# A change to a kernel

A Trainium2 kernel in raw Bass. Each change is traced through the code before it is run; then its result is given, and at the end why.

## The inputs

From the reference program:

~~~python
kernel_name = 'mk_adj_preln_d2_adj_512_130db9'
_drawn_inputs = setup_inputs
def setup_inputs(seed: int = 0):
    np.random.seed(seed)
    _w = jnp.asarray
    def _rec_inputs():
        import jax
        import jax.numpy as jnp
        _gk = jax.random.key(seed)
        x = 7.22e-05 + 1 * jax.random.normal(jax.random.fold_in(_gk, 1), (64, 256, 512), jnp.float32)
        _a = jax.random.bernoulli(jax.random.fold_in(_gk, 2), 0.125, (64, 256, 256))
        _a = jnp.logical_or(_a, jnp.swapaxes(_a, -1, -2))
        _a = jnp.logical_or(_a, jnp.eye(256, dtype=bool))
        _af = _a.astype(jnp.float32)
        _af = _af * jax.random.uniform(jax.random.fold_in(_gk, 3), (64, 256, 256), jnp.float32, 0.05, 1)
        adj = _af
        return x, adj
    x, adj = _rec_inputs()
    def _L0_gnn_setup():
        import jax, jax.numpy as jnp
        import numpy as np
        B, N, D = (8, 2048, 512)
        key = jax.random.key(seed)
        ks = jax.random.split(key, 8)
        scale = 0.5 / np.sqrt(D)
        x = jax.random.normal(ks[0], (B, N, D), dtype=jnp.float32)
        adj = jax.random.uniform(ks[1], (B, N, N), dtype=jnp.float32)
        Wq_w = jax.random.normal(ks[2], (D, D), dtype=jnp.float32) * scale
        Wk_w = jax.random.normal(ks[3], (D, D), dtype=jnp.float32) * scale
        Wv_w = jax.random.normal(ks[4], (D, D), dtype=jnp.float32) * scale
        Wq_b = jnp.zeros((D,), dtype=jnp.float32)
        Wk_b = jnp.zeros((D,), dtype=jnp.float32)
        Wv_b = jnp.zeros((D,), dtype=jnp.float32)
        return {'x': x, 'adj': adj, 'Wq_w': Wq_w, 'Wq_b': Wq_b, 'Wk_w': Wk_w, 'Wk_b': Wk_b, 'Wv_w': Wv_w, 'Wv_b': Wv_b}
    _L0_gnn_all = _L0_gnn_setup()
    _L0_gnn_in = {k: v for k, v in _L0_gnn_all.items() if k in ('Wq_w', 'Wq_b', 'Wk_w', 'Wk_b', 'Wv_w', 'Wv_b', )}
    del _L0_gnn_all
    def _L1_gnn_setup():
        import jax, jax.numpy as jnp
        import numpy as np
        EPS = 1e-06
        key = jax.random.key(seed)
        k1, k2, k3 = jax.random.split(key, 3)
        B, N, F, O = (8, 4096, 512, 512)
        x = jax.random.normal(k1, (B, N, F), dtype=jnp.float32)
        adj = jax.random.uniform(k2, (B, N, N), dtype=jnp.float32)
        W = jax.random.normal(k3, (O, 2 * F), dtype=jnp.float32) * (1.0 / np.sqrt(2 * F))
        return {'x': x, 'adj': adj, 'W': W}
    _L1_gnn_all = _L1_gnn_setup()
    _L1_gnn_in = {k: v for k, v in _L1_gnn_all.items() if k in ('W', )}
    del _L1_gnn_all
    return {
        "x": x,
        "adj": adj,
        "L0_gnn_Wq_w": _L0_gnn_in["Wq_w"],
        "L0_gnn_Wq_b": _L0_gnn_in["Wq_b"],
        "L0_gnn_Wk_w": _L0_gnn_in["Wk_w"],
        "L0_gnn_Wk_b": _L0_gnn_in["Wk_b"],
        "L0_gnn_Wv_w": _L0_gnn_in["Wv_w"],
        "L0_gnn_Wv_b": _L0_gnn_in["Wv_b"],
        "L1_gnn_W": _L1_gnn_in["W"],
    }
def setup_inputs(seed=0):
    import zlib
    import numpy as np
    out = dict(_drawn_inputs(seed))
    spreads = {'L0_gnn_Wq_b': (0.0, 0.1), 'L0_gnn_Wk_b': (0.0, 0.1), 'L0_gnn_Wv_b': (0.0, 0.1)}
    factors = {}
    for name, (base, spread) in spreads.items():
        noise = np.random.default_rng([zlib.crc32(name.encode()), seed]).standard_normal(out[name].shape)
        drawn = base * np.exp(spread * noise) if base else spread * noise
        out[name] = jnp.asarray(drawn.astype(out[name].dtype))
    for name, factor in factors.items():
        out[name] = (out[name] * factor).astype(out[name].dtype)
    return out
~~~

## The kernel

This version passes the check below. Parts that the changes do not touch are left out, as marked.

~~~python
from contextlib import ExitStack
import concourse.bass as bass
from concourse import mybir
F32 = mybir.dt.float32
F32R = mybir.dt.float32r
I32 = mybir.dt.int32
ALU = mybir.AluOpType
ACT = mybir.ActivationFunctionType
AX_X = mybir.AxisListType.X
P = 128
LN_EPS = 1e-5
DEG_EPS = 1e-6
Q = 32
A11, A12, S1, S3, S2, A22, S4 = range(1, 8)
B11, B21, T3, T1, T2, T4, B22 = range(1, 8)
PRODUCTS = (A11, A12, S1, S2, S3, A22, S4)
WEIGHTS = (B11, B21, T1, T2, T3, T4, B22)
ROUNDS = 2
# ... lines 19 to 25 stand in the diff
    return ROUNDS * p + r + 1
def gnn_layers(nc, x, x_t, adj, adj_t, wq, bq, wk, bk, wv_t, bv, w1_t, out):
    graphs, nodes, dim = x.shape
    G = 2
    PAIRS = graphs // G
    NT = nodes // P
    T = G * NT
    DT = dim // P
    N = T * P
    assert graphs % G == 0 and PAIRS >= 4 and NT == 2 and T == 4 and DT == 4 and dim == 512
    x_d = x.rearrange("(i g) (t p) d -> i p (g t) d", g=G, p=P)
    adj_d = adj.rearrange("(i g) (t p) j -> i p (g t) j", g=G, p=P)
    adjT_d = adj_t.rearrange("(i g) (t p) n -> i p (g t) n", g=G, p=P)
    out_d = out.rearrange("(i g) (t p) d -> i (g t) p d", g=G, p=P)
    turned_d = nc.dram_tensor("turned_store", (2, G, P // Q, Q, P // Q, DT * NT * Q), F32, kind="Internal").ap()
    n_d = nc.dram_tensor("n_store", (2, P, DT, dim), F32, kind="Internal").ap()
    t_d = nc.dram_tensor("t_store", (2, P, DT, dim), F32, kind="Internal").ap()
    with ExitStack() as ctx:
        def sb(name, shape, dt=F32):
            return ctx.enter_context(nc.sbuf_tensor(name, shape, dt))
        def sem(name):
            return ctx.enter_context(nc.semaphore(name))
# ... lines 48 to 50 left out
        mix_l = {m: sb(f"mix{m}_l", [P, 2, dim], F32R) for m in (B11, B21, T3, T4, B22)}
        mix_h[T1], mix_l[T1] = n_h[:, 0:2, :], n_l[:, 0:2, :]
        mix_h[T2], mix_l[T2] = n_h[:, 2:4, :], n_l[:, 2:4, :]
        hT_h, hT_l = sb("hT_h", [P, DT, N], F32R), sb("hT_l", [P, DT, N], F32R)
        with nc.sbuf_tensor("g_full", [P, 2, 2, N], F32) as g_full:
            wz_raw = (g_full[:, 0], g_full[:, 1])
            u2 = (g_full[:, 0, 1, :], g_full[:, 1, 1, :])
        g_h, g_l = sb("g_h", [P, 2, N], F32R), sb("g_l", [P, 2, N], F32R)
        part_h = {A11: g_h[:, 0, :], A12: g_h[:, 1, :], S4: g_h[:, 0, :],
                  S1: hT_h[:, 0, :], S2: hT_h[:, 1, :], S3: hT_h[:, 2, :], A22: hT_h[:, 3, :]}
        part_l = {A11: g_l[:, 0, :], A12: g_l[:, 1, :], S4: g_l[:, 0, :],
                  S1: hT_l[:, 0, :], S2: hT_l[:, 1, :], S3: hT_l[:, 2, :], A22: hT_l[:, 3, :]}
        kz_h, kz_l = sb("kz_h", [P, 4, 512], F32R), sb("kz_l", [P, 4, 512], F32R)
        v_h, v_l = sb("v_h", [P, T, dim], F32R), sb("v_l", [P, T, dim], F32R)
        w_h, w_l = sb("w_h", [P, G, NT, nodes], F32R), sb("w_l", [P, G, NT, nodes], F32R)
        at_h, at_l = sb("at_h", [P, T, nodes], F32R), sb("at_l", [P, T, nodes], F32R)
        x_in = sb("x_in", [P, T, dim])
        xb = sb("xb", [P, T, dim])
        x1 = sb("x1", [P, T, dim])
# ... lines 70 to 80 stand in the diff
        turned = sb("turned", [P, G, P // Q, DT, NT, Q])
        adj_last = blocks[:, :, :, :, :].rearrange("p j c t b -> p (j c t b)").rearrange("p (t n) -> p t n", n=nodes)
        turned_w = turned[:, :, :, :, :, :].rearrange("p g i c t b -> p (g i c t b)").rearrange("p (t o) -> p t o", o=dim)
        wh_raw = (x1[:, 0:2, :], x1[:, 2:4, :])
        mix_raw = {B11: wz_raw[0], B21: wz_raw[1], B22: wh_raw[1], T3: wb_parts, T1: wh_raw[0], T2: wh_raw[1], T4: wz_raw[1]}
        at_w = tuple(a[:, :, :].rearrange("p t n -> p (t n)").rearrange("p (k o) -> p k o", o=dim) for a in (at_h, at_l))
        ident = sb("ident", [P, P])
        diagonal = sb("diagonal", [P, P], I32)
        ones = sb("ones", [P, 2], F32R)
        minus_half = sb("minus_half", [P, NT])
        bv_b = sb("bv_b", [P, dim])
        u_b = sb("u_b", [P, dim])
        bq_c, bk_c = sb("bq_c", [P, DT]), sb("bk_c", [P, DT])
        kp_bias = sb("kp_bias", [P, DT])
        bqk = sb("bqk", [P, 1])
        key_bias = sb("key_bias", [P, T])
        stats = [sb(f"stats{n}", [P, T, 6]) for n in range(2)]
        mean_var = [sb(f"mean_var{n}", [P, T, 2]) for n in range(2)]
        var_eps = [sb(f"var_eps{n}", [P, T]) for n in range(2)]
# ... lines 100 to 102 left out
        deg, deg_inv = sb("deg", [P, T]), sb("deg_inv", [P, T])
        sums, sum_inv = sb("sums", [P, T]), sb("sum_inv", [P, T])
        bank = [ctx.enter_context(nc.psum_tensor(f"bank{b}", [P, 512], F32)) for b in range(8)]
# ... lines 106 to 116 left out
        mixed, mix_high, mix_split = sem("mixed"), sem("mix_high"), sem("mix_split")
# ... lines 118 to 120 left out
        h_stored, g_stored = [sem(f"h_stored{g}") for g in range(G)], [sem(f"g_stored{g}") for g in range(G)]
        h_moved, g_moved = [sem(f"h_moved{g}") for g in range(G)], [sem(f"g_moved{g}") for g in range(G)]
# ... lines 123 to 138 left out
        p0_copied, u2_copied, u3_copied = sem("p0_copied"), sem("u2_copied"), sem("u3_copied")
        ha1_done, ha0_done = sem("ha1_done"), sem("ha0_done")
        z_high, z_split = sem("z_high"), sem("z_split")
# ... lines 142 to 147 stand in the diff
        az_psum, y_done, x2_done = sem("az_psum"), sem("y_done"), sem("x2_done")
        def steps(engine, first_step, step, last_step, final_step):
            first_step()
            step(1)
            with engine.Fori(2, PAIRS - 1) as i:
                step(i)
            last_step(PAIRS - 1)
            final_step(PAIRS)
        def is_first(i):
            return isinstance(i, int) and i == 1
# ... lines 158 to 160 left out
            return transposed[:, :, t * P:(t + 1) * P].rearrange("p c (i b) -> p c i b", b=Q)
        def quarter(g, k):
# ... lines 163 to 168 stand in the diff
        def part_source(j, m):
            return {A11: quarter(0, 0), A12: quarter(0, 1), A22: quarter(1, 1), S3: quarter(1, 0)}.get(m, staged(j))
        def part_blocks(part):
            return part.rearrange("p (k i b) -> p i k b", i=P // Q, b=Q)
        def split_w(engine, i, g):
            engine.wait_ge(w_high, G * i + g + 1)
# ... lines 175 to 180 stand in the diff
            def load_x(i):
                sp.dma_start(x_in[:, :, :], x_d[i]).then_inc(x_loaded, 16)
# ... lines 183 to 192 left out
            def move_g(j, with_t=True):
                for g in range(G):
# ... lines 195 to 201 left out
            def store_t(k, done):
                sp.wait_ge(mix_split, done)
# ... lines 204 to 209 left out
            def load_n(j, p):
                half = slice(2 * (p - 2), 2 * (p - 1))
                sp.wait_ge(p_psum, PER_PAIR * j + products_done(p, 1))
# ... lines 213 to 219 stand in the diff
                    sp.wait_ge(x2_done, T * j + t + 1)
                    sp.dma_start(out_d[j, t], src[:, t, :]).then_inc(out_stored[t], 16)
            for o in range(DT):
                rows = slice(o * P, (o + 1) * P)
                sp.dma_start(x1[:, o, :], wq[rows]).then_inc(wqk_loaded[o], 16)
                sp.dma_start(xb[:, o, :], wk[rows]).then_inc(wqk_loaded[o], 16)
# ... lines 226 to 230 left out
            sp.dma_start(bv_b[:, :], bv.rearrange("(a d) -> a d", a=1).to_broadcast([P, dim])).then_inc(bv_loaded, 16)
            load_adjT(0)
            sp.dma_start(turned_w, wv_t.rearrange("(t p) o -> p t o", p=P)).then_inc(wv_loaded, 16)
            for k in range(2):
                sp.dma_start(wz_raw[k], w1_t[dim:2 * dim].rearrange("(t p) o -> p t o", p=P)[:, 2 * k:2 * k + 2, :]
# ... lines 236 to 238 left out
            sp.dma_start(x1[:, :, :], w1_t[0:dim].rearrange("(t p) o -> p t o", p=P)).then_inc(wh_loaded, 16)
            sp.wait_ge(xb_done, T)
            load_x(1)
            def first_step():
# ... lines 243 to 249 left out
                store_t(1, T2)
                load_adj(0)
# ... lines 252 to 256 left out
            def step(i):
# ... lines 258 to 260 left out
                if is_first(i):
# ... lines 262 to 266 left out
                load_n(j, 3)
                store_blocks(0, 1, h_turned, T * (i + 1), h_stored)
# ... lines 269 to 276 stand in the diff
                j = i - 1
                move_g(j)
# ... lines 279 to 284 left out
            for t in range(T):
                sp.wait_ge(out_stored[t], 16 * PAIRS)
        @block.gpsimd
        def _(pool):
# ... lines 289 to 296 left out
            def scale_and_shift(n, i, g):
                tiles = slice(NT * g, NT * g + NT)
                pool.wait_ge(moments_done[n], 2 * (G * i + g + 1))
                pool.tensor_tensor(rs[n][:, 0, tiles], var_eps[n][:, tiles], minus_half[:, :],
                                   ALU.pow).then_inc(rstd_done[n], 1)
                pool.wait_ge(rstd_done[n], 2 * (G * i + g) + 1)
                pool.tensor_tensor(half_rstd[n][:, tiles], rs[n][:, 0, tiles], minus_half[:, :],
                                   ALU.mult).then_inc(rstd_done[n], 1)
                pool.wait_ge(rstd_done[n], 2 * (G * i + g) + 2)
                pool.tensor_tensor(rs[n][:, 1, tiles], mean_sum[n][:, tiles], half_rstd[n][:, tiles],
                                   ALU.mult).then_inc(shift_done[n], 1)
            def add_bv(i, t):
                if t == 0:
                    pool.wait_ge(x_loaded, 16 * (i + 1))
                pool.tensor_tensor(xb[:, t, :], x_in[:, t, :], bv_b[:, :], ALU.add).then_inc(xb_done, 1)
# ... lines 312 to 315 left out
            def low_part(j, m):
                pool.wait_ge(part_high, 7 * j + m)
                pool.tensor_tensor(part_blocks(part_l[m]), part_source(j, m), part_blocks(part_h[m]).bitcast(F32),
                                   ALU.subtract).then_inc(part_split, 1)
            def low_mix(m):
                hi, lo = at_w if m in (T1, T2) else (mix_h[m][:, :, :], mix_l[m][:, :, :])
                pool.wait_ge(mix_high, m)
                pool.tensor_tensor(lo, mix_raw[m], hi.bitcast(F32), ALU.subtract).then_inc(mix_split, 1)
            def mix(dst, a, b):
# ... lines 325 to 332 stand in the diff
                                   ALU.subtract).then_inc(at_split, 1)
            def begin(i):
# ... lines 335 to 341 left out
            for g in range(G):
# ... lines 343 to 345 left out
            def first_step():
# ... lines 347 to 359 left out
                pool.wait_ge(b22_split, 1)
                mix(wh_raw[1], wh_raw[1], wh_raw[0])
# ... lines 362 to 367 stand in the diff
                    low_hT(1, t)
                low_at(0)
            def step(i):
# ... lines 371 to 374 left out
                low_part(j, A11)
                low_part(j, A12)
                scale_and_shift(0, i + 1, 1)
# ... lines 378 to 386 stand in the diff
            def last_step(i):
                j = i - 1
                begin(i)
                split_w(pool, i, 0)
# ... lines 391 to 396 stand in the diff
                scale_and_shift(1, i, 0)
                low_part(j, S4)
                scale_and_shift(1, i, 1)
            def final_step(i):
                j = i - 1
                low_part(j, A11)
                low_part(j, A12)
                for m in (S1, S3, S2):
                    low_part(j, m)
                low_at(j)
                low_part(j, A22)
                low_part(j, S4)
            steps(pool, first_step, step, last_step, final_step)
        @block.tensor
        def _(pe):
            def product(dst, terms, start=True, stop=True, more=False):
                for n, (lh, ll, rh, rl) in enumerate(terms):
# ... lines 414 to 416 left out
                    mm = pe.matmul(dst, ll, rh, start=False, stop=last, skip_group_check=more)
                return mm
            def turn_first(dt):
# ... lines 420 to 423 left out
                for t in range(T):
                    mm = pe.transpose(bank[TR_BANK + dt % 2][:, t * P:(t + 1) * P], h[:, t, dt * P:(dt + 1) * P], ident[:, :])
                mm.then_inc(first_psum, 1)
            for o in range(DT):
                pe.wait_ge(wqk_loaded[o], 32)
                for t in range(DT):
                    mm = pe.matmul(bank[t][:, :], xb[:, o, t * P:(t + 1) * P], x1[:, o, :],
                                   start=(o == 0), stop=(o == DT - 1))
                    if o == DT - 1:
                        mm.then_inc(setup_psum, 1)
# ... lines 434 to 439 left out
            pe.matmul(bank[5][:, :], ones_f, wb_parts[:, 0, :], start=True, stop=True).then_inc(setup_psum, 1)
            turn_first(2)
            turn_first(3)
            for t in range(DT):
                pe.matmul(bank[4][:, t:t + 1], wb_parts[:, 1, t * P:(t + 1) * P], ones_f[:, 0:1], start=True, stop=True)
            pe.matmul(bank[4][:, DT:DT + 1], ones_f, sums[:, 0:1], start=True, stop=True).then_inc(setup_psum, 1)
            pe.wait_ge(n_split, DT)
            def kp(i, dt):
                cols = slice(dt * P, (dt + 1) * P)
                product(bank[KP_BANK[dt]][:, :],
# ... lines 450 to 456 left out
            def all_kp(i):
                pe.wait_ge(hT_split, T * i)
# ... lines 459 to 469 stand in the diff
                for kt in range(NT):
                    keys = slice(g * nodes + kt * P, g * nodes + (kt + 1) * P)
                    dst = bank[SCORE_BANK[g]][:, kt * nodes:(kt + 1) * nodes]
# ... lines 473 to 479 left out
                    else:
                        mm = product(dst, terms)
                mm.then_inc(score_psum, 1)
            def v(i, t):
                if t >= 2:
                    pe.wait_ge(exp_done, NT * (G * i + t - 1))
                rows = slice(t * P, (t + 1) * P)
                product(bank[V_BANK[t]][:, :], [(hT_h[:, c, rows], hT_l[:, c, rows], wv_h[:, c, :], wv_l[:, c, :])
                                                for c in range(DT)]).then_inc(v_psum, 1)
# ... lines 489 to 496 stand in the diff
                if qt == 0:
                    pe.wait_ge(v_split, T * i + NT * (g + 1))
                    pe.wait_ge(w_split, G * i + g + 1)
                cols = slice(qt * P, (qt + 1) * P)
                product(bank[dst][:, :],
                        [(w_h[:, g, c, cols], w_l[:, g, c, cols], v_h[:, NT * g + c, :], v_l[:, NT * g + c, :])
                         for c in range(NT)]).then_inc(av_psum, 1)
            def strassen(j, p, r):
                part, weight = PRODUCTS[p], WEIGHTS[p]
                dst = {0: X_BANK, 1: Y_BANK, 2: Z_BANK, 3: X_BANK, 4: X_BANK, 5: X_BANK, 6: Z_BANK}[p][r]
                rows = [slice(c * ROUNDS * P + r * P, c * ROUNDS * P + (r + 1) * P) for c in range(2)]
                product(bank[dst][:, :],
                        [(part_h[part][:, rows[c]], part_l[part][:, rows[c]], mix_h[weight][:, c, :], mix_l[weight][:, c, :])
                         for c in range(2)], start=p < 3, more=p in (3, 4, 5, 6)).then_inc(p_psum, 1)
            def az(j, t, dst):
                g, it = divmod(t, NT)
                rows = slice(it * P, (it + 1) * P)
                product(bank[dst][:, :],
# ... lines 515 to 541 left out
            def step(i):
# ... lines 543 to 545 left out
                if is_first(i):
                    pe.wait_ge(mix_split, T2)
# ... lines 548 to 558 left out
                pe.wait_ge(part_split, 7 * j + S2)
                pe.wait_ge(t_loaded, 64 * (j + 1))
                pe.wait_ge(p0_copied, ROUNDS * j + 1)
                strassen(j, 3, 0)
                pe.wait_ge(p0_copied, ROUNDS * j + 2)
                strassen(j, 3, 1)
                pe.wait_ge(at_split, j + 1)
                pe.wait_ge(z_split, T * j + NT)
                pe.wait_ge(v_split, T * (i + 1))
                az(j, 0, AZ_BANK[0])
                pe.wait_ge(u2_copied, ROUNDS * j + 1)
                strassen(j, 4, 0)
# ... lines 571 to 576 stand in the diff
                pe.wait_ge(u3_copied, ROUNDS * j + 1)
                strassen(j, 5, 0)
                pe.wait_ge(u3_copied, ROUNDS * j + 2)
                strassen(j, 5, 1)
                pe.wait_ge(part_split, 7 * j + S4)
                pe.wait_ge(ha1_done, ROUNDS * j + 1)
                strassen(j, 6, 0)
                pe.wait_ge(ha1_done, ROUNDS * j + 2)
                strassen(j, 6, 1)
                pe.wait_ge(z_split, T * (j + 1))
# ... lines 587 to 594 stand in the diff
                pe.wait_ge(y_done, T * j + 2)
                av(i, 2, AV_BANK[2])
                pe.wait_ge(y_done, T * j + 3)
                av(i, 3, AV_BANK[3])
            def last_step(i):
# ... lines 600 to 608 stand in the diff
                pe.wait_ge(part_split, 7 * j + A12)
                pe.wait_ge(x1_done, T * i + 1)
                strassen(j, 1, 0)
                pe.wait_ge(sum_inv_done, i + 1)
# ... lines 613 to 618 left out
                pe.wait_ge(part_split, 7 * j + S2)
                pe.wait_ge(t_loaded, 64 * (j + 1))
                pe.wait_ge(p0_copied, ROUNDS * j + 1)
                strassen(j, 3, 0)
                pe.wait_ge(p0_copied, ROUNDS * j + 2)
                strassen(j, 3, 1)
                pe.wait_ge(at_split, j + 1)
                pe.wait_ge(z_split, T * j + NT)
                pe.wait_ge(x1_done, T * (i + 1))
                az(j, 0, LAST_AZ_BANK[0])
                pe.wait_ge(u2_copied, ROUNDS * j + 1)
                strassen(j, 4, 0)
                pe.wait_ge(u2_copied, ROUNDS * j + 2)
                strassen(j, 4, 1)
                az(j, 1, LAST_AZ_BANK[1])
                pe.wait_ge(part_split, 7 * j + A22)
                pe.wait_ge(u3_copied, ROUNDS * j + 1)
                strassen(j, 5, 0)
                pe.wait_ge(u3_copied, ROUNDS * j + 2)
                strassen(j, 5, 1)
                pe.wait_ge(part_split, 7 * j + S4)
                pe.wait_ge(ha1_done, ROUNDS * j + 1)
                strassen(j, 6, 0)
                pe.wait_ge(ha1_done, ROUNDS * j + 2)
                strassen(j, 6, 1)
                pe.wait_ge(z_split, T * (j + 1))
                pe.wait_ge(ha0_done, ROUNDS * j + 1)
                az(j, 2, LAST_AZ_BANK[2])
                pe.wait_ge(ha0_done, ROUNDS * j + 2)
                az(j, 3, LAST_AZ_BANK[3])
            def final_step(i):
# ... lines 650 to 657 left out
                pe.wait_ge(y_done, T * j - 1)
                strassen(j, 2, 0)
                pe.wait_ge(y_done, T * j)
                strassen(j, 2, 1)
                pe.wait_ge(part_split, 7 * j + S2)
                pe.wait_ge(p0_copied, ROUNDS * j + 1)
                strassen(j, 3, 0)
                pe.wait_ge(p0_copied, ROUNDS * j + 2)
                strassen(j, 3, 1)
                pe.wait_ge(at_split, j + 1)
                pe.wait_ge(z_split, T * j + NT)
                az(j, 0, AZ_BANK[0])
                pe.wait_ge(u2_copied, ROUNDS * j + 1)
                strassen(j, 4, 0)
                pe.wait_ge(u2_copied, ROUNDS * j + 2)
                strassen(j, 4, 1)
                az(j, 1, AZ_BANK[1])
                pe.wait_ge(part_split, 7 * j + A22)
                pe.wait_ge(u3_copied, ROUNDS * j + 1)
                strassen(j, 5, 0)
                pe.wait_ge(u3_copied, ROUNDS * j + 2)
                strassen(j, 5, 1)
                pe.wait_ge(part_split, 7 * j + S4)
                pe.wait_ge(ha1_done, ROUNDS * j + 1)
                strassen(j, 6, 0)
                pe.wait_ge(ha1_done, ROUNDS * j + 2)
                strassen(j, 6, 1)
                pe.wait_ge(z_split, T * (j + 1))
# ... lines 686 to 689 left out
        def _(act):
            def high(dst, src, full, count, done):
                act.wait_ge(full, count)
                nc.scalar.activation(dst, src, ACT.Copy).then_inc(done, 1)
            def relu_norm(n, src, i, t):
                if t % NT == 0:
                    act.wait_ge(shift_done[n], G * i + t // NT + 1)
                nc.scalar.activation(h[:, t, :], src[:, t, :], ACT.Relu, bias=rs[n][:, 1, t:t + 1],
                                     scale=rs[n][:, 0, t:t + 1]).then_inc(h_done[n], 1)
            def high_hT(i, t):
                if t % NT == 0:
                    act.wait_ge(h_moved[t // NT], 64 * i)
                nc.scalar.activation(by_blocks(hT_h, t), turned_tile(t), ACT.Copy).then_inc(hT_high, 1)
            def high_mix(m):
                dst = at_w[0] if m in (T1, T2) else mix_h[m][:, :, :]
                nc.scalar.activation(dst, mix_raw[m], ACT.Copy).then_inc(mix_high, 1)
            for t in range(T):
                relu_norm(0, x_in, 0, t)
            for t in range(DT):
                high(n_h[:, t, :], bank[t][:, :], setup_psum, t + 1, n_high)
            for dt in range(DT):
                high(hT_h[:, dt, :], bank[TR_BANK + dt % 2][:, :], first_psum, dt + 1, first_high)
# ... lines 712 to 715 left out
            def high_kp(i, dt):
                act.wait_ge(kp_psum, DT * i + dt + 1)
                nc.scalar.activation(kz_h[:, dt, :], bank[KP_BANK[dt]][:, :], ACT.Identity,
                                     bias=kp_bias[:, dt:dt + 1]).then_inc(kp_high, 1)
            def exp(i, g):
                act.wait_ge(score_psum, G * i + g + 1)
                for kt in range(NT):
                    nc.scalar.activation(w[:, g, kt, :], bank[SCORE_BANK[g]][:, kt * nodes:(kt + 1) * nodes], ACT.Exp,
                                         bias=key_bias[:, NT * g + kt:NT * g + kt + 1]).then_inc(exp_done, 1)
            def high_v(i, t):
                high(v_h[:, t, :], bank[V_BANK[t]][:, :], v_psum, T * i + t + 1, v_high)
            def high_w(i, g):
# ... lines 728 to 735 stand in the diff
                act.wait_ge(p_psum, PER_PAIR * j + products_done(0, r))
# ... lines 737 to 743 stand in the diff
            def high_z(j, t):
                g, r = divmod(t, NT)
                if g == 0:
                    high(kz_h[:, t, :], z_sum[r], z_summed, ROUNDS * j + r + 1, z_high)
                else:
                    high(kz_h[:, t, :], bank[X_BANK[r]][:, :], p_psum, PER_PAIR * j + products_done(5, r), z_high)
            def high_at(i):
                nc.scalar.activation(at_h[:, :, :], adjT[:, :, :], ACT.Copy).then_inc(at_high, 1)
            def first_step():
# ... lines 753 to 766 left out
                act.wait_ge(mix_split, T3)
                for g in range(G):
                    exp(0, g)
                act.wait_ge(mixed, 3)
                act.wait_ge(t_stored, 32)
                high_mix(T2)
# ... lines 773 to 778 stand in the diff
                act.wait_ge(mixed, 4)
                high_mix(T4)
# ... lines 781 to 786 left out
            def layer0(i):
# ... lines 788 to 802 left out
                if is_first(i):
                    act.wait_ge(mix_split, T4)
                else:
                    act.wait_ge(p_psum, PER_PAIR * j)
                    act.wait_ge(y_done, T * j - NT)
# ... lines 808 to 812 left out
            def step(i):
# ... lines 814 to 823 left out
                act.wait_ge(combined, 4 * j + 2)
                high_part(j, S3)
# ... lines 826 to 847 stand in the diff
                high_z(j, 3)
                act.wait_ge(p_psum, PER_PAIR * j + products_done(5, 1))
# ... lines 850 to 853 left out
                high_at(i)
            def last_step(i):
# ... lines 856 to 865 stand in the diff
                high_part(j, S3)
# ... lines 867 to 873 stand in the diff
                high_part(j, S4)
                high_z(j, 0)
                relu_norm(1, x_in, i, 0)
                relu_norm(1, x_in, i, 1)
                high_z(j, 1)
                relu_norm(1, x_in, i, 2)
# ... lines 880 to 886 stand in the diff
                high_z(j, 3)
            def final_step(i):
# ... lines 889 to 892 left out
                act.wait_ge(y_done, T * j - NT)
# ... lines 894 to 904 left out
                high_part(j, S2)
                high_z(j, 0)
                high_z(j, 1)
                high_part(j, A22)
                act.wait_ge(combined, 4 * j + 4)
# ... lines 910 to 916 stand in the diff
                high_z(j, 3)
            steps(act, first_step, step, last_step, final_step)
        @block.vector
        def _(dve):
# ... lines 921 to 940 left out
            def moments(n, i, g):
                tiles = slice(NT * g, NT * g + NT)
                dve.wait_ge(stats_done[n], T * i + NT * (g + 1))
                nc.vector.tensor_tensor(mean_sum[n][:, tiles], stats[n][:, tiles, 1], stats[n][:, tiles, 4],
                                        ALU.add).then_inc(moments_done[n], 1)
# ... lines 946 to 948 left out
                nc.vector.tensor_scalar(var_eps[n][:, tiles], mean_var[n][:, tiles, 1], LN_EPS, None,
                                        ALU.add).then_inc(moments_done[n], 1)
# ... lines 951 to 955 left out
            def degrees(i):
                dve.wait_ge(adj_loaded, 16 * (i + 1))
                nc.vector.tensor_reduce(deg[:, :], adj_last if is_last(i) else adj_in, AX_X, ALU.add).then_inc(deg_done, 1)
# ... lines 959 to 961 left out
                nc.vector.reciprocal(deg_inv[:, :], deg[:, :]).then_inc(deg_done, 1)
            def key_bias_of(i, t, ahead=True):
# ... lines 964 to 967 left out
                nc.vector.tensor_tensor_reduce(h[:, t, :], h[:, t, :], u_b[:, :], 1.0, bqk[:, 0:1],
                                               ALU.mult, ALU.add, key_bias[:, t:t + 1]).then_inc(key_bias_done, 1)
# ... lines 970 to 972 left out
            for o in range(DT):
                dve.wait_ge(wqk_loaded[o], 32)
                for k, (rows, bias) in enumerate(((xb, bq_c), (x1, bk_c))):
# ... lines 976 to 978 left out
                    else:
                        dve.wait_ge(parts_done, 2 * o - 1 + k)
                        nc.vector.scalar_tensor_tensor(out=wb_parts[:, k, :], in0=rows[:, o, :], scalar=bias[:, o:o + 1],
                                                       in1=wb_parts[:, k, :], op0=ALU.mult,
                                                       op1=ALU.add).then_inc(parts_done, 1)
# ... lines 984 to 991 left out
            nc.vector.tensor_copy(u_b[:, :], bank[5][:, :]).then_inc(u_done, 1)
            low(wv_l[:, :, :], turned_w, wv_h[:, :, :], wv_high, 1, wv_split)
            dve.wait_ge(setup_psum, DT + 2)
            nc.vector.tensor_copy(kp_bias[:, :], bank[4][:, 0:DT]).then_inc(bias_columns_done, 1)
            nc.vector.tensor_copy(bqk[:, :], bank[4][:, DT:DT + 1]).then_inc(bias_columns_done, 1)
            dve.wait_ge(bias_columns_done, 2)
            dve.wait_ge(u_done, 1)
            def low_kp(i, dt):
                dve.wait_ge(kp_high, DT * i + dt + 1)
                nc.vector.scalar_tensor_tensor(out=kz_l[:, dt, :], in0=bank[KP_BANK[dt]][:, :],
                                               scalar=kp_bias[:, dt:dt + 1], in1=kz_h[:, dt, :].bitcast(F32),
                                               op0=ALU.add, op1=ALU.subtract).then_inc(kp_split, 1)
# ... lines 1004 to 1016 left out
            def combine_s1(j):
                dve.wait_ge(g_moved[1], 64 * (j + 1))
                combine(staged(j), quarter(1, 0), quarter(1, 1), ALU.add)
# ... lines 1020 to 1025 left out
            def combine_s4(j):
                dve.wait_ge(part_split, 7 * j + S2)
                combine(staged(j), quarter(0, 1), staged(j), ALU.subtract)
            def sum_z(j, r):
                dve.wait_ge(p_psum, PER_PAIR * j + products_done(1, r))
                dve.wait_ge(p0_copied, ROUNDS * j + r + 1)
                nc.vector.tensor_tensor(z_sum[r], bank[Y_BANK[r]][:, :], z_sum[r], ALU.add).then_inc(z_summed, 1)
            def low_z(j, t):
                g, r = divmod(t, NT)
# ... lines 1035 to 1041 stand in the diff
                nc.vector.tensor_tensor(u2[r], bank[Z_BANK[r]][:, :], u2[r], ALU.add).then_inc(ha0_done, 1)
            def layer1_result(j, t, az_bank, place):
                g, r = divmod(t, NT)
                dve.wait_ge(az_psum, T * j + t + 1)
                if t == 0:
                    dve.wait_ge(part_split, 7 * j + S4)
                else:
# ... lines 1049 to 1055 stand in the diff
                                               op0=ALU.max, op1=ALU.add).then_inc(x2_done, 1)
            def layer0_result(i, t, av_bank, dst, free=None):
                dve.wait_ge(xb_done, T * i + t + 1)
# ... lines 1059 to 1061 left out
                nc.vector.scalar_tensor_tensor(out=dst[:, t, :], in0=bank[av_bank][:, :],
                                               scalar=sum_inv[:, t:t + 1], in1=xb[:, t, :],
                                               op0=ALU.mult, op1=ALU.add).then_inc(x1_done, 1)
# ... lines 1065 to 1067 left out
            def sum_inverses(i, sum_bank, key_biases):
                dve.wait_ge(key_bias_done, key_biases)
                dve.wait_ge(sum_psum, i + 1)
                own = h[:, 0, :].rearrange("p (t n) -> p t n", t=T)
                every = bank[sum_bank][:, :].rearrange("p (t n) -> p t n", t=T)
                mask = diagonal[:, :].rearrange("p (a n) -> p a n", a=1).to_broadcast([P, T, P])
                nc.vector.tensor_tensor(own.bitcast(I32), every.bitcast(I32), mask,
                                        ALU.bitwise_and).then_inc(sum_taken, 1)
                dve.wait_ge(sum_taken, 2 * i + 1)
                nc.vector.tensor_reduce(sums[:, :], own, AX_X, ALU.add).then_inc(sum_taken, 1)
                dve.wait_ge(sum_taken, 2 * i + 2)
                nc.vector.reciprocal(sum_inv[:, :], sums[:, :]).then_inc(sum_inv_done, 1)
                dve.wait_ge(sum_inv_done, i + 1)
# ... lines 1081 to 1091 left out
            def first_step():
# ... lines 1093 to 1103 left out
                low_v(0, 0)
                for g in range(G):
# ... lines 1106 to 1111 stand in the diff
                low_v(0, 3)
                key_bias_of(1, 1)
                sum_inverses(0, SUM_BANK, T + 1)
# ... lines 1115 to 1119 left out
                dve.wait_ge(mix_split, T2)
                finish_layer0(0, AV_BANK, x1, None)
# ... lines 1122 to 1134 left out
            def step(i):
# ... lines 1136 to 1155 left out
                dve.wait_ge(part_split, 7 * j + A22)
# ... lines 1157 to 1174 left out
            def last_step(i):
# ... lines 1176 to 1195 left out
                dve.wait_ge(part_split, 7 * j + S4)
# ... lines 1197 to 1251 left out
~~~

## The check

Each version is built for the chip and then run in the instruction-level simulator with its race detector on. The run must end, and the outputs must be finite and agree with the reference within bounds. A version can fail by a data race, a semaphore race, a deadlock, NaN or inf, wrong values, a read of memory that it has not written, or a refusal by the build. The simulator fills memory that was never written with NaN and refuses most reads of bytes that still belong to an earlier tile.

## Change 1, to the kernel above

~~~diff
--- before.py
+++ after.py
@@ -19,7 +19,7 @@
 PER_PAIR = len(PRODUCTS) * ROUNDS
 X_BANK, Y_BANK, Z_BANK = (4, 2), (5, 6), (7, 3)
 KP_BANK, V_BANK, SCORE_BANK = (5, 6, 2, 7), (3, 7, 0, 1), (0, 1)
-AZ_BANK, AV_BANK, SUM_BANK = (1, 0, 4, 2), (3, 1, 0, 4), 7
+AZ_BANK, AV_BANK, SUM_BANK = (1, 0, 4, 2), (3, 1, 0, 4), 6
 LAST_AZ_BANK, LAST_AV_BANK, LAST_SUM_BANK = (1, 0, 7, 3), (5, 3, 7, 1), 6
 TR_BANK = 6
 def products_done(p, r):
@@ -70,11 +70,13 @@
         h = sb("h", [P, T, dim])
         y = sb("y", [P, dim])
         adjT = sb("adjT", [P, T, nodes])
-        with nc.sbuf_tensor("z_full", [P, ROUNDS, dim], F32) as z_full:
-            z_sum = (z_full[:, 0], z_full[:, 1])
-        sum_h, sum_l = sb("sum_h", [P, G, nodes], F32R), sb("sum_l", [P, G, nodes], F32R)
-        w = sb("w", [P, G, NT, nodes])
-        ha1 = tuple(w[:, r, :, :].rearrange("p t n -> p (t n)") for r in range(ROUNDS))
+        z_full = sb("z_full", [P, ROUNDS, dim])
+        z_sum = (z_full[:, 0], z_full[:, 1])
+        with nc.sbuf_tensor("w", [P, G, NT, nodes], F32) as w:
+            pass
+        sum_space = sb("sum_space", [P, G, NT, nodes], F32R)
+        sum_parts = sum_space[:, :, 1, :]
+        HALF = P // 2
         adj_in = w[:, :, :, :].rearrange("p g t n -> p (g t) n")
         wb_parts = w[:, :, :, :].rearrange("p g t n -> p g (t n)")
         blocks = sb("blocks", [P, Q // 8, DT, NT, Q])
@@ -142,6 +144,7 @@
         score_psum, exp_done = sem("score_psum"), sem("exp_done")
         w_done, w_high, w_split, w_summed = sem("w_done"), sem("w_high"), sem("w_split"), sem("w_summed")
         sum_taken = sem("sum_taken")
+        sum_moved, sum_folded = sem("sum_moved"), sem("sum_folded")
         sum_high, sum_split = sem("sum_high"), sem("sum_split")
         sum_psum, sum_inv_done = sem("sum_psum"), sem("sum_inv_done")
         av_psum, x1_done = sem("av_psum"), sem("x1_done")
@@ -163,6 +166,8 @@
             return turned[:, g, :, 2 * k:2 * k + 2, :, :].rearrange("p i c t b -> p i (c t) b")
         def is_last(j):
             return isinstance(j, int) and j == PAIRS - 1
+        def ha1(j, r):
+            return xb[:, 1 + r, :] if isinstance(j, int) and j == PAIRS - 2 else z_sum[r]
         def staged(j):
             place = xb[:, 0, :] if is_last(j) else y[:, :]
             return place.rearrange("p (i k b) -> p i k b", i=P // Q, b=Q)
@@ -175,6 +180,10 @@
             engine.tensor_tensor(w_l[:, g], w[:, g], w_h[:, g].bitcast(F32), ALU.subtract).then_inc(w_split, 1)
             engine.wait_ge(w_split, G * i + g + 1)
             engine.tensor_tensor(w[:, g, 0, :], w[:, g, 0, :], w[:, g, 1, :], ALU.add).then_inc(w_summed, 1)
+        def fold_sums(engine, i):
+            engine.wait_ge(sum_moved, i + 1)
+            engine.tensor_tensor(w[0:HALF, :, 0, :], w[0:HALF, :, 0, :], w[0:HALF, :, 1, :],
+                                 ALU.add).then_inc(sum_folded, 1)
         block = ctx.enter_context(nc.Block())
         @block.sync
         def _(sp):
@@ -213,7 +222,7 @@
                 sp.dma_start(n_h[:, half, :].bitcast(F32), n_d[0, :, half, :]).then_inc(n_loaded, 16)
                 sp.dma_start(n_l[:, half, :].bitcast(F32), n_d[1, :, half, :]).then_inc(n_loaded, 16)
             def load_adj(i):
-                sp.wait_ge(sum_split, i + 1)
+                sp.wait_ge(sum_psum, i + 1)
                 sp.dma_start(adj_in, adj_d[i]).then_inc(adj_loaded, 16)
             def store_out(j, src):
                 for t in range(T):
@@ -269,8 +278,8 @@
                 load_turned(0, 0, h_moved)
                 sp.wait_ge(h_stored[1], 16 * (i + 1))
                 load_turned(0, 1, h_moved)
+                load_adj(i)
                 store_out(j, x1)
-                load_adj(i)
                 sp.wait_ge(at_split, i + 1)
                 load_adjT(i + 1)
             def last_step(i):
@@ -325,8 +334,9 @@
                 pool.tensor_tensor(dst, a, b, ALU.subtract).then_inc(mixed, 1)
             def low_sum(i):
                 pool.wait_ge(sum_high, i + 1)
-                pool.tensor_tensor(sum_l[:, :, :], w[:, :, 0, :], sum_h[:, :, :].bitcast(F32),
+                pool.tensor_tensor(sum_parts[HALF:P], w[0:HALF, :, 0, :], sum_parts[0:HALF].bitcast(F32),
                                    ALU.subtract).then_inc(sum_split, 1)
+                pool.wait_ge(sum_split, i + 1)
             def low_at(i):
                 pool.wait_ge(at_high, i + 1)
                 pool.tensor_tensor(at_l[:, :, :], adjT[:, :, :], at_h[:, :, :].bitcast(F32),
@@ -362,6 +372,7 @@
                 pool.wait_ge(mixed, 3)
                 mix(wz_raw[1], wz_raw[1], wh_raw[1])
                 low_mix(T2)
+                pool.wait_ge(mix_split, T2)
                 low_sum(0)
                 low_mix(T4)
                 for t in range(NT):
@@ -378,9 +389,11 @@
                 low_part(j, S1)
                 low_part(j, S3)
                 split_w(pool, i, 1)
-                for m in (S2, A22, S4):
-                    low_part(j, m)
+                low_part(j, S2)
+                low_part(j, A22)
+                fold_sums(pool, i)
                 low_sum(i)
+                low_part(j, S4)
                 for t in range(T):
                     low_hT(i + 1, t)
                 low_at(i)
@@ -391,6 +404,7 @@
                 low_part(j, A11)
                 low_part(j, A12)
                 split_w(pool, i, 1)
+                fold_sums(pool, i)
                 low_sum(i)
                 for m in (S1, S3, S2, A22):
                     low_part(j, m)
@@ -459,11 +473,11 @@
                 if not is_first(i):
                     pe.wait_ge(n_loaded, 64 * (i - 1))
                 kp(i, 0)
+                pe.wait_ge(sum_inv_done, i)
                 kp(i, 1)
                 if not is_first(i):
                     pe.wait_ge(y_done, T * (i - 1))
                 kp(i, 2)
-                pe.wait_ge(sum_inv_done, i)
                 kp(i, 3)
             def scores(i, g):
                 queries = slice(g * nodes, (g + 1) * nodes)
@@ -489,8 +503,7 @@
             def sum_weights(i, dst):
                 pe.wait_ge(sum_split, i + 1)
                 every, all_ones = bank[dst][:, :], ones[:, 0:1].to_broadcast([P, P])
-                pe.matmul(every, all_ones, sum_h[:, :, :].rearrange("p g n -> p (g n)"), start=True, stop=False)
-                mm = pe.matmul(every, all_ones, sum_l[:, :, :].rearrange("p g n -> p (g n)"), start=False, stop=True)
+                mm = pe.matmul(every.rearrange("p (g n) -> p g n", g=G), all_ones, sum_parts, start=True, stop=True)
                 mm.then_inc(sum_psum, 1)
             def av(i, t, dst):
                 g, qt = divmod(t, NT)
@@ -571,6 +584,7 @@
                 pe.wait_ge(u2_copied, ROUNDS * j + 2)
                 strassen(j, 4, 1)
                 az(j, 1, AZ_BANK[1])
+                sum_weights(i, SUM_BANK)
                 pe.wait_ge(part_split, 7 * j + A22)
                 if is_first(i):
                     pe.wait_ge(mix_split, T4)
@@ -587,8 +601,6 @@
                 az(j, 2, AZ_BANK[2])
                 az(j, 3, AZ_BANK[3])
                 pe.wait_ge(ha0_done, ROUNDS * j + 1)
-                sum_weights(i, SUM_BANK)
-                pe.wait_ge(ha0_done, ROUNDS * j + 2)
                 av(i, 0, AV_BANK[0])
                 pe.wait_ge(y_done, T * j + 1)
                 av(i, 1, AV_BANK[1])
@@ -600,9 +612,10 @@
                 j = i - 1
                 layer0(i)
                 av(i, 0, LAST_AV_BANK[0])
+                av(i, 1, LAST_AV_BANK[1])
                 sum_weights(i, LAST_SUM_BANK)
-                for t in range(1, T):
-                    av(i, t, LAST_AV_BANK[t])
+                av(i, 2, LAST_AV_BANK[2])
+                av(i, 3, LAST_AV_BANK[3])
                 pe.wait_ge(part_split, 7 * j + A11)
                 strassen(j, 0, 0)
                 strassen(j, 0, 1)
@@ -728,8 +741,11 @@
                 act.wait_ge(w_done, G * i + g + 1)
                 nc.scalar.activation(w_h[:, g], w[:, g], ACT.Copy).then_inc(w_high, 1)
             def high_sum(i):
+                act.wait_ge(sum_folded, i + 1)
+                nc.scalar.activation(sum_parts[0:HALF], w[0:HALF, :, 0, :], ACT.Copy).then_inc(sum_high, 1)
+            def move_sum(i):
                 act.wait_ge(w_summed, G * (i + 1))
-                nc.scalar.activation(sum_h[:, :, :], w[:, :, 0, :], ACT.Copy).then_inc(sum_high, 1)
+                nc.scalar.activation(w[0:HALF, :, 1, :], w[HALF:P, :, 0, :], ACT.Copy).then_inc(sum_moved, 1)
             def high_part(j, m):
                 nc.scalar.activation(part_blocks(part_h[m]), part_source(j, m), ACT.Copy).then_inc(part_high, 1)
             def copy_p0(j, r):
@@ -737,7 +753,7 @@
                 nc.scalar.activation(z_sum[r], bank[X_BANK[r]][:, :], ACT.Copy).then_inc(p0_copied, 1)
             def copy_u3(j, r):
                 act.wait_ge(p_psum, PER_PAIR * j + products_done(4, r))
-                nc.scalar.activation(ha1[r], bank[X_BANK[r]][:, :], ACT.Copy).then_inc(u3_copied, 1)
+                nc.scalar.activation(ha1(j, r), bank[X_BANK[r]][:, :], ACT.Copy).then_inc(u3_copied, 1)
             def copy_u2(j, r):
                 act.wait_ge(p_psum, PER_PAIR * j + products_done(3, r))
                 nc.scalar.activation(u2[r], bank[X_BANK[r]][:, :], ACT.Copy).then_inc(u2_copied, 1)
@@ -773,6 +789,7 @@
                 for g in range(G):
                     high_w(0, g)
                 high_v(0, 1)
+                move_sum(0)
                 high_sum(0)
                 high_v(0, 2)
                 high_v(0, 3)
@@ -826,22 +843,23 @@
                 relu_norm(0, x_in, i + 1, 2)
                 relu_norm(0, x_in, i + 1, 3)
                 high_v(i, 3)
-                act.wait_ge(sum_psum, i)
+                if not is_first(i):
+                    act.wait_ge(y_done, T * j)
                 copy_p0(j, 0)
                 copy_p0(j, 1)
+                move_sum(i)
                 act.wait_ge(combined, 4 * j + 3)
                 high_part(j, S2)
                 high_part(j, A22)
                 high_z(j, 0)
                 high_z(j, 1)
+                high_sum(i)
                 act.wait_ge(combined, 4 * j + 4)
                 act.wait_ge(p_psum, PER_PAIR * j + products_done(0, 1))
                 high_part(j, S4)
                 copy_u2(j, 0)
                 copy_u2(j, 1)
                 act.wait_ge(z_split, T * j + NT)
-                high_sum(i)
-                act.wait_ge(sum_split, i + 1)
                 copy_u3(j, 0)
                 copy_u3(j, 1)
                 high_z(j, 2)
@@ -856,10 +874,10 @@
                 j = i - 1
                 layer0(i)
                 high_v(i, 1)
-                act.wait_ge(z_split, T * j)
-                high_sum(i)
+                move_sum(i)
                 high_v(i, 2)
                 high_v(i, 3)
+                high_sum(i)
                 act.wait_ge(combined, 4 * j + 1)
                 high_part(j, S1)
                 act.wait_ge(combined, 4 * j + 2)
@@ -867,7 +885,7 @@
                 act.wait_ge(combined, 4 * j + 3)
                 high_part(j, S2)
                 high_part(j, A22)
-                act.wait_ge(sum_psum, i + 1)
+                act.wait_ge(y_done, T * j)
                 copy_p0(j, 0)
                 copy_p0(j, 1)
                 act.wait_ge(combined, 4 * j + 4)
@@ -880,7 +898,6 @@
                 relu_norm(1, x_in, i, 3)
                 copy_u2(j, 0)
                 copy_u2(j, 1)
-                act.wait_ge(sum_split, i + 1)
                 copy_u3(j, 0)
                 copy_u3(j, 1)
                 high_z(j, 2)
@@ -910,7 +927,7 @@
                 high_part(j, S4)
                 copy_u2(j, 0)
                 copy_u2(j, 1)
-                act.wait_ge(y_done, T * j)
+                act.wait_ge(z_split, T * j + NT)
                 copy_u3(j, 0)
                 copy_u3(j, 1)
                 high_z(j, 2)
@@ -1035,7 +1052,7 @@
                 low(kz_l[:, t, :], z_sum[r] if g == 0 else bank[X_BANK[r]][:, :], kz_h[:, t, :], z_high, T * j + t + 1, z_split)
             def sum_ha1(j, r):
                 dve.wait_ge(u3_copied, ROUNDS * j + r + 1)
-                nc.vector.tensor_tensor(ha1[r], bank[Z_BANK[r]][:, :], ha1[r], ALU.add).then_inc(ha1_done, 1)
+                nc.vector.tensor_tensor(ha1(j, r), bank[Z_BANK[r]][:, :], ha1(j, r), ALU.add).then_inc(ha1_done, 1)
             def sum_ha0(j, r):
                 dve.wait_ge(p_psum, PER_PAIR * j + products_done(6, r))
                 dve.wait_ge(u2_copied, ROUNDS * j + r + 1)
@@ -1049,7 +1066,7 @@
                     dve.wait_ge(x2_done, T * j + t)
                 dve.wait_ge(*((ha0_done, ROUNDS * j + r + 1) if g == 0 else (ha1_done, ROUNDS * j + r + 1)))
                 nc.vector.scalar_tensor_tensor(out=y[:, :], in0=bank[az_bank][:, :],
-                                               scalar=deg_inv[:, t:t + 1], in1=(u2, ha1)[g][r],
+                                               scalar=deg_inv[:, t:t + 1], in1=u2[r] if g == 0 else ha1(j, r),
                                                op0=ALU.mult, op1=ALU.add).then_inc(y_done, 1)
                 dve.wait_ge(y_done, T * j + t + 1)
                 nc.vector.scalar_tensor_tensor(out=place[:, t, :], in0=y[:, :], scalar=0.0, in1=place[:, t, :],
@@ -1106,6 +1123,7 @@
                     weigh(0, g)
                 for g in range(G):
                     split_w(dve, 0, g)
+                fold_sums(dve, 0)
                 low_v(0, 1)
                 low_v(0, 2)
                 key_bias_of(1, 0)
~~~

### Trace

1. The hunks in order.
 - `SUM_BANK` goes from 7 to 6.
 - `z_full` becomes its own SBUF tensor of 4 KiB per partition. `w` becomes a released `with` tensor, and `sum_space` (`[P, G, NT, nodes]`, F32R, 4 KiB) is allocated next, so it lies on the same bytes as `w`. `sum_parts` is `sum_space[:, :, 1, :]`. `sum_h` and `sum_l` go.
 - `ha1(j, r)` is now `z_sum[r]`, or `xb[:, 1 + r]` for j == PAIRS - 2.
 - New `sum_moved`, `sum_folded`, `fold_sums`, `move_sum`; `high_sum` and `low_sum` work on 64 partitions.
 - `load_adj` waits on `sum_psum`, and is moved before `store_out`.
 - `sum_weights` becomes one matmul, placed after az 1. The `sum_inv_done` wait moves before kp 1.
 - Waits in act around `copy_p0` and `copy_u3` change.

2. Layout. Which bytes did the old tensors share? In the old code `z_full` was released and followed by `sum_h`, `sum_l` (2 KiB each), so z_sum lay on the sums; `ha1` lay on `w`. Now z_sum is separate and the sums lie on `w`. Old: 4 KiB shared plus `w` 4 KiB; new: 4 KiB z plus 4 KiB shared. Growth is zero.

3. The fold by hand. After `split_w`, `w[:, g, 0, :]` holds the sum over key tiles, on 128 partitions. `move_sum` writes `w[0:64, :, 1, :]` from `w[64:128, :, 0, :]`: start partitions 64 and 0, ScalarE, one input. `fold_sums` adds slots 0 and 1 on partitions 0 to 63, both inputs starting at 0. `high_sum` writes `sum_parts[0:64]`, which is slot 1 of the same bytes, from slot 0. `low_sum` writes `sum_parts[64:128]` = slot 0 minus high, with inputs both on partitions 0 to 63 and output at 64. The matmul contracts 128 partitions of ones against highs and lows: the column total. Values are right, provided each overwritten slot is finished with.

4. Does `move_sum` overwrite slot 1 while something still reads it? Readers of `w[:, g, 1]` between `weigh` and `move_sum` are `high_w`, the low subtract and the `w_summed` add. `move_sum` waits `w_summed >= G*(i+1)`; the add follows the wait on `w_split`, and the last reader of slot 1 is that add. With both g counted, closed provided w_summed increments are ordered on one engine: DVE for pair 0, pool later. Closed.
 `low_sum` writes slot 1 of partitions 64 to 127; their last reader is the same add, reached through `sum_high >= i+1`, `sum_folded`, `sum_moved`. `high_sum` writes slot 1 of partitions 0 to 63, read by the fold, which it waits on. Slot 0 of partitions 0 to 63 is written by the fold and then read by `high_sum` and `low_sum`. Closed.

5. Next writer of those bytes: `load_adj(i)` into `adj_in`, now behind `sum_psum >= i+1`. The matmul waits on `sum_split`, so highs and lows are read before the load. `weigh(i+1)` writes `w` after degrees and adjacency, all after the load. `wb_parts` in setup also lies on `w` and precedes all. At the last pair `adj_last` is in `blocks`, so no load into `w` is needed; `weigh` in pair i reads `adj_in` and writes `w` as before.

6. Where did `ha1` on `w` protect something? `ha1` now lies on z_sum: `copy_u3(j, r)` writes z_sum[r] in a step behind `z_split >= T*j + NT`. The last z_sum readers before it are `high_z` 0 and 1 and `low_z` 0 and 1. z_split T*j+2 covers low_z 0 and 1, and each low waits z_high. Closed. `high_z(j, 0)` and `(j, 1)` precede on the same engine.
 Next `copy_p0(j+1, r)` writes z_sum[r]; the last reader is `layer1_result(j, 2 or 3)`, counted by y_done T*j+3 and T*j+4. In step i the new wait is `y_done >= T*j` with j = i - 1, which is all results of pair j - 1. Closed. For i = 1, nothing earlier used z_sum; nothing to wait for.

7. The last step, j = PAIRS - 2: `ha1` is `xb[:, 1 + r]`. Is `xb` then free? `layer0_result(i, t)` reads xb[:, t] for i = PAIRS - 1 and must be done before `copy_u3`. In last_step pe waits `x1_done >= T*(i + 1)` before az(j, 0), and strassen(j, 4, 0) follows az(j, 0) on the PE queue; `copy_u3(j, 0)` waits `p_psum` at products_done(4, 0), so it follows every x1_done. Closed. `copy_u3` in last_step has no z_split need, since it writes xb. But why xb? `copy_p0(PAIRS - 1)` in final_step writes z_sum perhaps before results 2 and 3 of pair PAIRS - 2 finish; xb avoids that. In final_step `staged(j)` uses `xb[:, 0]`, distinct from slots 1 and 2. `ha1(PAIRS-1)` is z_sum, and final_step `copy_u3` now waits `z_split >= T*j + NT`. Closed. In final_step copy_p0 on z_sum against pair PAIRS - 2's last z_sum readers: low_z 0 and 1. copy_p0 stands on act behind `y_done` (`act.wait_ge(y_done, T * j - NT)` stands printed), and results 0 and 1 of the pair come after az 0, which PE issued after waiting z_split T*j'+NT. Closed.
 `ha1` in the Fori has a symbolic j, so `isinstance` gives z_sum there; last_step passes the integer PAIRS - 2 and first_step makes no ha1. step(1) has j = 0, and PAIRS is 32, so 0 is not PAIRS - 2.

8. Bank 6. `SUM_BANK` 6 is Y_BANK[1] and KP_BANK[1]. In step, `sum_weights(i, 6)` stands after az(j, 1, bank 0). What holds bank 6 then? strassen(j, 1, 1) wrote it; its reader, `sum_z(j, 1)`, must be done. `z_split >= T*j + NT` was waited before az(j, 0), and low_z(j, 1) follows high_z, which waits `z_summed`. But strassen p = 3, 5 use X_BANK and p = 4 is X too; only p = 1 uses Y. Bank 6 is also TR_BANK in setup only. Closed. Next writer: kp(i+1, 1) to bank 6, now behind `sum_inv_done >= i+1`, placed before kp 1; `sum_inverses` reads the bank before that. Within a step AV banks are 3, 1, 0, 4 and AZ 1, 0, 4, 2: none is 6. In last_step LAST_SUM_BANK is 6 with all_kp's wait on `sum_inv_done >= i`. Closed.

9. For pair 0, SUM_BANK 6 in first_step: bank 6 held KP 1 before, read by low_kp long before the scores, whose probabilities feed the sum. Closed by kz. The av(0, 0) banks are unaffected.

10. Removed PE wait: `ha0_done >= ROUNDS*j + 2` before av(i, 0, bank 3). av 0 writes bank 3 = Z_BANK[1], read by sum_ha0(j, 1) and sum_ha1(j, 1). The remaining wait is `ha0_done >= ROUNDS*j + 1`, which covers round 0 only, bank 7. Is bank 3 otherwise held? sum_ha0(j, 1) reads `bank[Z_BANK[1]]` = bank 3 after strassen(j, 6, 1). The printed diff shows context:

   az(j, 2, AZ_BANK[2]) / az(j, 3, AZ_BANK[3]) / `pe.wait_ge(ha0_done, ROUNDS * j + 1)` / `av(i, 0, AV_BANK[0])`.

 The old order waited +1 for bank 7 (the old SUM_BANK) and +2 for bank 3.

11. Does another line close it? `av` itself waits only when qt == 0, on `v_split` and `w_split`, which concern operands. `z_split >= T*(j + 1)` at the head orders low_z(j, 3), which needs products_done(5, 1), not the read of bank 3 by `sum_ha0(j, 1)`, which needs `products_done(6, 1)`. The last step, by contrast, puts `ha0_done >= ROUNDS * j + 2` before writing bank 3 with az(j, 3), after that same z_split wait. az(j, 2) and az(j, 3) are in PE order and bring no DVE wait. `y_done >= T*j + 1` comes only after av 0. DVE's step body is left out, so its exact order is unseen, but a ha0_done of 2j+1 is met when `sum_ha0(j, 0)` is done and `sum_ha0(j, 1)` may still be reading.
 For i = 1, j = 0: ha0_done 1 lets av(1, 0) write bank 3 with `start`, while `sum_ha0(0, 1)` reads bank 3 on DVE and counts 2. The Trainium skill says that TensorE writing and VectorE reading one bank and quadrant at once collide, with nothing arbitrating. Not closed.

12. Remaining places. `fold_sums` for pair 0 runs on DVE, waiting `sum_moved` that act raises after `w_summed` 2 from DVE: no cycle. In step, pool folds after A22; `move_sum` stands in act before S2, needing `w_summed`, which pool gives at `split_w(i, 1)` before low_part S2. `low_part(A22)` needs act's high A22, after move_sum. `high_sum` waits the fold, and pool reaches it after A22; acyclic. PE's `sum_weights` precedes strassen 5 and needs low_sum, which needs only high_sum. Pool's S4 follows low_sum. No cycle found.
 `load_adj(i)` before `store_out(j, x1)`: sum_psum i+1 comes before the results, acyclic.

13. Weighing. The overlays, bank 6 and z_sum close. The one access left open is av(i, 0) into bank 3 against `sum_ha0(j, 1)`, met first at i = 1 and on each Fori step. The surviving wait guards bank 7, which this spot no longer writes. The forecast is a data race on PSUM bank 3, with the unseen DVE order as the doubt.

Verdict before the run: it fails with a data race (chance of passing: 12 in 100).

### Result

The version failed with a data race.

~~~text
PsumBankConflict: PSUM bank conflict (core 0): DVE READ(bank3) and the earlier PE WRITE(bank3) both use PSUM bank 3, partitions 0-31, and nothing orders them: the earlier instruction is PE instruction #466 and engine DVE is only synchronized with PE instructions through #448.
Prior Instruction I-1240 :  PE Matmult out=[dt.float32@bank3_set:[[512, 128], [1, 512]]] in=[dt.float32r@v_h_set+512:[[2048, 128], [1, 512]], dt.float32r@w_l_set+256:[[1024, 128], [1, 128]]] start_tensor_calc=False stop_tensor_calc=True tile_size=(128, 128) tile_position=(0, 0)  update:S[av_psum]++1
Current Instruction I-2852 : DVE TensorTensor wait:S[u2_copied]>=2 out=[dt.float32@g_full_set+1536:[[2048, 128], [1, 512]]] in=[dt.float32@bank3_set:[[512, 128], [1, 512]], dt.float32@g_full_set+1536:[[2048, 128], [1, 512]]] op=AluOpType.add  update:S[ha0_done]++1
~~~

## Trying a fix

Step 11 found it: PE instruction #466 is `av(1, 0)` writing bank 3, DVE I-2852 is `sum_ha0(0, 1)` reading it, and DVE is synchronized only through #448. The PE wait must count both rounds, `ha0_done` 2j + 2; only this `av` overwrites that unread bank.

~~~diff
--- before.py
+++ after.py
@@ -601,5 +601,5 @@
                 az(j, 2, AZ_BANK[2])
                 az(j, 3, AZ_BANK[3])
-                pe.wait_ge(ha0_done, ROUNDS * j + 1)
+                pe.wait_ge(ha0_done, ROUNDS * j + 2)
                 av(i, 0, AV_BANK[0])
                 pe.wait_ge(y_done, T * j + 1)
~~~

The second increment of `ha0_done` in a pair comes from `sum_ha0(j, 1)`, so `av(i, 0)` starts after the read of bank 3; the count also covers round 0 and bank 7. The version before the change had the same wait before this `av`, so a deadlock is unlikely. The remaining risk is a fault that this one hid, in left-out lines or in the new placement of the sums. Chance of passing: 85 in 100.

The patched version passed the check.

The pass confirms that the raised count orders the bank 3 read before `av(i, 0)`; the patched version was not run on a chip. The patch cures the fault with no more order than before the change, when `av(i, 0)` also stood behind 2j + 2. It gives up the overlap of `av(i, 0)` with `sum_ha0(j, 1)`; apart from the lowered count, every part of the change stays. The printed lines show no other place to mend.

## Why change 1 failed

The deciding rule, from the Trainium skill's page on PSUM, is that a TensorE write and a VectorE read of one bank and quadrant must be ordered; at the same time they raise `PSUM_COLLISION` and can return wrong data. Before the change, `pe.wait_ge(ha0_done, ROUNDS * j + 2)` after `sum_weights` held `av(i, 0, AV_BANK[0])` back.

The trace in hindsight. The forecast was right. Steps 10 and 11 decided it: the `+ 1` count covers bank 7 only, and neither `z_split` nor the `az` calls order `sum_ha0(j, 1)`. Step 11 also named the right trip, i = 1, j = 0.

One side remark is false: step 5 says that `weigh` in pair i reads `adj_in`. `adj_in` is a view of `w`, which `exp` writes for pair i, and pair i's adjacency is loaded there only behind `sum_psum >= i + 1`. The verdict does not rest on that remark.

Step 11 rested on the left-out DVE body only for its doubt, which the message settles with "nothing orders them". Steps 9 and 12 lean partly on left-out lines. The patched version keeps the fold, the sums on `w`, bank 6 for the sums and the moved `ha1`; its pass shows that the checker accepts them together, and settles nothing about a chip. The trace named no second fault, and the run showed none.

To carry over. When a PSUM write moves and a wait beside it goes, look up which bank each remaining count frees and match it to the bank that the next matmul writes: here round 0's count freed bank 7 while `av(i, 0)` wrote bank 3.
